# Macaron transformer block: top-1 MoE, multi-head attention, top-1 MoE, with residuals

A Trainium2 kernel in raw Bass, and a series of changes to it. Each change is traced through the code, then its result is given.

Phase 0 normalizes the 4096 tokens in four groups of eight tiles, picks one expert per token, scatters token rows into `disp[0]` by indirect DMA, and runs eight experts whose results go to `x1_dram`. Attention then runs over 16 batches of eight head pairs; `run` issues two leading batches, a device loop and four trailing ones, and each compute engine's `batch` walks eight steps `p` that overlap neighbouring pairs and batches. The phase-1 routing of finished batches is woven into the same steps, with a single row tile, and the phase-1 experts follow into `out`. The engines have separate programs, and in this kernel only semaphore counts order them; two dependent instructions of VectorE, ScalarE or GPSIMD need such counts or an explicit drain too.

## The inputs

The reference program's inputs, by name, type and shape:

~~~text
L0_attn_x: float32 [16, 256, 128]
L0_attn_w_q: float32 [16, 128, 64]
L0_attn_w_k: float32 [16, 128, 64]
L0_attn_w_v: float32 [16, 128, 64]
L0_attn_w_o: float32 [1024, 128]
L0_ffn_gate_weight: float32 [8, 128]
L0_ffn_ln_gamma: float32 [128]
L0_ffn_ln_beta: float32 [128]
L0_ffn_wi: float32 [8, 128, 512]
L0_ffn_wo: float32 [8, 512, 128]
L0_ffn_conf_w1: float32 [64, 128]
L0_ffn_conf_b1: float32 [64]
L0_ffn_conf_w2: float32 [1, 64]
L0_ffn_conf_b2: float32 [1]
L0_ffn_comp_w: float32 [1, 128]
L0_ffn_comp_b: float32 [1]
~~~

## The kernel

This version passes the check below. Parts that the changes do not touch are left out, as marked.

~~~python
import numpy as np
import concourse.bass as bass
from concourse import mybir
from contextlib import ExitStack
F32 = mybir.dt.float32
F32R = mybir.dt.float32r
BF16 = mybir.dt.bfloat16
I32 = mybir.dt.int32
ALU = mybir.AluOpType
ACT = mybir.ActivationFunctionType
AX = mybir.AxisListType
P = 128
D = 128
NB, SEQ = 16, 256
NT = NB * SEQ // P
NH, DK = 16, 64
NPAIR = NH // 2
NE, FF = 8, 512
CAP = 256
SLOTS = NE * CAP
NI = FF // P
GT = 8
NG = NT // GT
BT = SEQ // P
EPS = 1e-5
SCALE = 1.0 / float(np.sqrt(DK))
NOSLOT = 2 * SLOTS
ROW_RES, ROW_ID, ROW_WT, ROW = D, 2 * D, 2 * D + 1, 2 * D + 2
NOTOK = 2 * NT * P
def macaron_kernel(nc, x, w_qT, w_kT, w_v, w_o, gate, gamma, beta, wi, wo, ident_in, before_in, ebase_in, rev_in,
                   noslot_in, tokid_in, empty_in, out):
    ctx = ExitStack()
    with ctx:
        def sb(name, shape, dt=F32):
            return ctx.enter_context(nc.sbuf_tensor(name, shape, dt))
        def sem(name):
            return ctx.enter_context(nc.semaphore(name))
        X = sb("X", [P, NT, D])
        ident = sb("ident", [P, P])
        before = sb("before", [P, P], BF16)
        ones = sb("ones", [P, P], BF16)
        tri_f = sb("tri_f", [P, P])
        ebase = sb("ebase", [P, NE])
        rev = sb("rev", [P, NE])
        noslot = sb("noslot", [P, GT])
        gcol = sb("gcol", [P, 1])
        bcol = sb("bcol", [P, 1])
        gateT = sb("gateT", [P, NE])
        mhalf = sb("mhalf", [P, 2 * GT])
        wqk = sb("wqk", [P, 2 * NPAIR * D])
        wqT, wkT = [wqk[:, i * NPAIR * D:(i + 1) * NPAIR * D].rearrange("p (a d) -> p a d", a=NPAIR) for i in range(2)]
        wv = sb("wv", [P, NH * DK])
        wvh = sb("wvh", [P, NH * DK], F32R)
        wvl = sb("wvl", [P, NH * DK], F32R)
        woh = sb("woh", [P, NPAIR, D], F32R)
        wol = sb("wol", [P, NPAIR, D], F32R)
        ah = sb("ah", [P, NH, D], F32R)
        al = sb("al", [P, NH, D], F32R)
        shared = [sb(f"shared{q}", [P, GT * ROW]) for q in range(NG)]
        class Routing:
            def __init__(self, f, n, ring):
                self.n, self.ring = n, ring
                small = ("mean", "diff", "m2", "var", "rvar", "ratio", "rst", "amul", "lmax",
                         "cmax", "rank", "base", "keep", "den", "rden", "d1", "d2", "d3")
                wide = ("dlt", "exl", "cand", "hotf", "lg", "rkp", "rk", "rsel", "bsel")
# ... lines 66 to 79 left out
            def __call__(self, name, i):
                return self.tiles[name][i if self.ring > 1 else 0]
# ... lines 82 to 100 left out
        def behind(q, k):
            at0 = NI * CAP + k * BT * D
            return shared[q][:, at0:at0 + BT * D].rearrange("p (t d) -> p t d", d=D)
# ... lines 104 to 110 left out
        V = X[:, 0:16, :].rearrange("p (t c) d -> p t (c d)", t=BT)
# ... lines 112 to 122 left out
        SC = [[ctx.enter_context(nc.psum_tensor(f"SC{i}{c}", [P, 512], F32)) for c in range(2)] for i in range(2)]
        PT = [ctx.enter_context(nc.psum_tensor(f"PT{h}", [P, 512], F32)) for h in range(2)]
        PJ = ctx.enter_context(nc.psum_tensor("PJ", [P, 512], F32))
        Z = ctx.enter_context(nc.psum_tensor("Z", [P, 512], F32))
        disp = [nc.dram_tensor(f"disp{f}", [SLOTS, ROW], F32, kind="Internal").ap() for f in range(2)]
        x1_dram = nc.dram_tensor("x1_dram", [NT * P, D], F32, kind="Internal").ap()
# ... lines 129 to 133 left out
        R = []
        for f in range(2):
            R.append({k: sem(f"f{f}_{k}") for k in (
                "stats", "var_ready", "rstd_ready", "norm", "y_done", "tok_done", "tT_ps", "tT_ready", "logit_ps",
                "delta_ready", "exl_ready", "hot_ready", "hots", "rank_ps", "seen_done", "final", "dest_ready",
                "scattered", "first", "x_done", "stored", "logit_read", "rank_read", "aff", "id_set")})
        ein_in, ein_ps, ein_ready = [sem(f"ein_in{i}") for i in range(4)], sem("ein_ps"), sem("ein_ready")
        ew_in = [sem(f"ew_in{e}") for e in range(NE)]
        up_ps, gelu_done, down_ps, eres_ready = sem("up_ps"), sem("gelu_done"), sem("down_ps"), sem("eres_ready")
        eres_out = [sem(f"eres_out{i}") for i in range(2)]
        x1_in = [sem(f"x1_in{i}") for i in range(2)]
        ein_read, ein_hi, ewi_rounded, ewi_split = [sem(k) for k in ("ein_read", "ein_hi", "ewi_rounded", "ewi_split")]
        eid_ready, c_aff = sem("eid_ready"), sem("c_aff")
        c_stats, c_rstd, c_chain = sem("c_stats"), sem("c_rstd"), sem("c_chain")
        ya_ready, x_plus_ya = sem("ya_ready"), sem("x_plus_ya")
        yT_ps, yT_hi, yT_lo = sem("yT_ps"), sem("yT_hi"), sem("yT_lo")
        g_ps, g_hi, g_lo = sem("g_ps"), sem("g_hi"), sem("g_lo")
        v_ps, v_ready = sem("v_ps"), sem("v_ready")
        scores_ps, max_done, bias_ready = sem("scores_ps"), sem("max_done"), sem("bias_ready")
        exp_done, rsum_ready, prob_ready = sem("exp_done"), sem("rsum_ready"), sem("prob_ready")
        pT_ps, pT_even, pT_odd = sem("pT_ps"), sem("pT_even"), sem("pT_odd")
        z_ps, z_ready = sem("z_ps"), sem("z_ready")
        o_ps, oT_ready, o_back_ps, o_added = sem("o_ps"), sem("oT_ready"), sem("o_back_ps"), sem("o_added")
        z_lo, wo_in, wo_hi, wo_lo = sem("z_lo"), sem("wo_in"), sem("wo_hi"), sem("wo_lo")
        block = ctx.enter_context(nc.Block())
        ABANK = [SC[1][0], SC[1][1], PT[0], PT[1]]
        def heads4(t, q):
            return t[:, 8 * (q // 2):8 * (q // 2) + 8, :].rearrange("p (k two) d -> p k two d", two=2)[:, :, q % 2, :]
        def four(bank):
            return bank[:].rearrange("p (k d) -> p k d", k=4)
        def bc(ap, n):
            return ap.unsqueeze(2).to_broadcast([P, ap.shape[1], n])
        N_VAR = 7
        def dve_var(dve, stats, chain_sem, mean, diff, m2, vare, var, base):
            k = base
            nc.vector.tensor_tensor(mean, stats[:, :, 1], stats[:, :, 4], ALU.add).then_inc(chain_sem, 1)
            nc.vector.tensor_tensor(diff, stats[:, :, 1], stats[:, :, 4], ALU.subtract).then_inc(chain_sem, 1)
            nc.vector.tensor_tensor(m2, stats[:, :, 2], stats[:, :, 5], ALU.add).then_inc(chain_sem, 1)
            dve.wait_ge(chain_sem, k + 2)
            nc.vector.scalar_tensor_tensor(diff, diff, 0.25, diff, ALU.mult, ALU.mult).then_inc(chain_sem, 1)
            nc.vector.tensor_scalar(mean, mean, 0.5, None, ALU.mult).then_inc(chain_sem, 1)
            dve.wait_ge(chain_sem, k + 4)
            nc.vector.scalar_tensor_tensor(var, m2, 1.0 / D, diff, ALU.mult, ALU.add).then_inc(chain_sem, 1)
            dve.wait_ge(chain_sem, k + 6)
            nc.vector.tensor_scalar(vare, var, EPS, None, ALU.add).then_inc(chain_sem, 1)
        def is_first(i, n=1):
            return isinstance(i, int) and i < n
        def route_stats(dve, f, i, xs):
            r, s, n = rt[f], R[f], rt[f].n
            for j in range(n):
                ins = nc.vector.bn_stats(r("st", i)[:, j, :], xs[:, j, :])
            ins.then_inc(s["first"], 1)
            dve.wait_ge(s["first"], i + 1)
            b, vars_ = i * (N_VAR + 2), r("vars", i)
            dve_var(dve, r("st", i), s["stats"], r("mean", i)[:], r("diff", i)[:], r("m2", i)[:], vars_[:, 0:n],
                    r("var", i)[:], b)
            dve.wait_ge(s["stats"], b + N_VAR)
            nc.vector.reciprocal(r("rvar", i)[:], vars_[:, 0:n]).then_inc(s["stats"], 1)
            dve.wait_ge(s["stats"], b + N_VAR + 1)
            nc.vector.tensor_tensor(r("ratio", i)[:], r("rvar", i)[:], r("var", i)[:], ALU.mult) \
                .then_inc(s["stats"], 1)
            dve.wait_ge(s["stats"], b + N_VAR + 2)
            nc.vector.tensor_scalar(vars_[:, n:2 * n], r("ratio", i)[:], EPS, None, ALU.add) \
                .then_inc(s["var_ready"], 1)
        def route_rstd(pool, f, i):
            r, s = rt[f], R[f]
            pool.wait_ge(s["var_ready"], i + 1)
            nc.gpsimd.tensor_tensor(r("rstd", i)[:], r("vars", i)[:], mhalf[:, 0:2 * r.n], ALU.pow) \
                .then_inc(s["rstd_ready"], 1)
        def route_norm(dve, f, i, xs, ids):
            r, s, n = rt[f], R[f], rt[f].n
            row = r("row", i)
            mean, rst = r("mean", i), r("rst", i)
            rs, rs2 = r("rstd", i)[:, 0:n], r("rstd", i)[:, n:2 * n]
            amul, cadd = r("amul", i), r("cadd", i)
            dve.wait_ge(s["rstd_ready"], i + 1)
            nc.vector.tensor_tensor(rst[:], rs, rs2, ALU.mult).then_inc(s["norm"], 1)
            nc.vector.tensor_scalar(amul[:], rs, 0.5, 1.0, ALU.mult, ALU.add).then_inc(s["aff"], 1)
            nc.vector.scalar_tensor_tensor(cadd[:], rs, -0.5, mean[:], ALU.mult, ALU.mult).then_inc(s["aff"], 1)
            dve.wait_ge(s["norm"], i + 1)
            if r.ring == 1 and not is_first(i):
                dve.wait_ge(s["scattered"], i * n * 16)
                dve.wait_ge(s["stored"], i * 16)
            for j in range(n):
                ins = nc.vector.tensor_scalar(row[:, j, 0:D], xs[:, j, :], mean[:, j:j + 1], rst[:, j:j + 1],
                                              ALU.subtract, ALU.mult)
            ins.then_inc(s["tok_done"], 1)
            nc.vector.tensor_copy(row[:, :, ROW_ID], ids).then_inc(s["id_set"], 1)
            if f == 0:
                return
            dve.wait_ge(s["aff"], 2 * i + 2)
            for j in range(n):
                ins = nc.vector.tensor_scalar(row[:, j, ROW_RES:ROW_RES + D], xs[:, j, :], amul[:, j:j + 1],
                                              cadd[:, j:j + 1], ALU.mult, ALU.add)
            ins.then_inc(s["x_done"], 1)
        def read_logits(dve, f, i, logits):
            dve.wait_ge(R[f]["logit_ps"], i + 1)
            nc.vector.tensor_copy(rt[f]("lg", i)[:], logits).then_inc(R[f]["logit_read"], 1)
        def route_pick(dve, f, i):
            r, s, n = rt[f], R[f], rt[f].n
            b = i * 4
            lg, cand, hotf = r("lg", i)[:], r("cand", i)[:], r("hotf", i)[:]
            dve.wait_ge(s["logit_read"], i + 1)
            nc.vector.tensor_reduce(r("lmax", i)[:], lg, AX.X, ALU.max).then_inc(s["hots"], 1)
            dve.wait_ge(s["hots"], b + 1)
            nc.vector.tensor_tensor(r("dlt", i)[:], lg, bc(r("lmax", i)[:], NE), ALU.subtract) \
                .then_inc(s["delta_ready"], 1)
            dve.wait_ge(s["delta_ready"], i + 1)
            nc.vector.scalar_tensor_tensor(cand, r("dlt", i)[:], 0.0, rev[:].unsqueeze(1).to_broadcast([P, n, NE]),
                                           ALU.is_ge, ALU.mult).then_inc(s["hots"], 1)
            dve.wait_ge(s["hots"], b + 2)
            nc.vector.tensor_reduce(r("cmax", i)[:], cand, AX.X, ALU.max).then_inc(s["hots"], 1)
            dve.wait_ge(s["hots"], b + 3)
            nc.vector.tensor_tensor(hotf, cand, bc(r("cmax", i)[:], NE), ALU.is_equal).then_inc(s["hots"], 1)
            dve.wait_ge(s["hots"], b + 4)
            nc.vector.tensor_copy(r("hot", i)[:], hotf).then_inc(s["hot_ready"], 1)
        N_FINAL = 11
        def read_ranks(dve, f, i, ranks):
            r, n = rt[f], rt[f].n
            dve.wait_ge(R[f]["rank_ps"], i + 1)
            nc.vector.tensor_copy(r("rkp", i)[:], ranks[:, 0:n, :])
            nc.vector.tensor_copy(r("tot", i)[:], ranks[:, n, :]).then_inc(R[f]["rank_read"], 1)
        def route_final(dve, f, i):
# ... lines 257 to 259 left out
            tt, ts, stt = nc.vector.tensor_tensor, nc.vector.tensor_scalar, nc.vector.scalar_tensor_tensor
            tt(r("bsel", i)[:], hotf, ebase[:].unsqueeze(1).to_broadcast([P, n, NE]), ALU.mult).then_inc(fin, 1)
            dve.wait_ge(s["exl_ready"], i + 1)
            nc.vector.tensor_reduce(r("den", i)[:], r("exl", i)[:], AX.X, ALU.add).then_inc(fin, 1)
            if is_first(i):
                dve.wait_ge(consts, 4)
            else:
                dve.wait_ge(s["seen_done"], i)
            dve.wait_ge(s["rank_read"], i + 1)
            tt(r("rk", i)[:], r("rkp", i)[:], r.seen[:].unsqueeze(1).to_broadcast([P, n, NE]), ALU.add).then_inc(fin, 1)
            dve.wait_ge(fin, b + 3)
            tt(r.seen[:], r("tot", i)[:], r.seen[:], ALU.add).then_inc(s["seen_done"], 1)
            tt(r("rsel", i)[:], r("rk", i)[:], hotf, ALU.mult).then_inc(fin, 1)
            nc.vector.tensor_reduce(r("base", i)[:], r("bsel", i)[:], AX.X, ALU.add).then_inc(fin, 1)
            nc.vector.reciprocal(r("rden", i)[:], r("den", i)[:]).then_inc(fin, 1)
            dve.wait_ge(fin, b + 4)
            nc.vector.tensor_reduce(r("rank", i)[:], r("rsel", i)[:], AX.X, ALU.add).then_inc(fin, 1)
            dve.wait_ge(fin, b + 7)
            ts(r("keep", i)[:], r("rank", i)[:], float(CAP), None, ALU.is_lt).then_inc(fin, 1)
            tt(r("d1", i)[:], r("rank", i)[:], r("base", i)[:], ALU.add).then_inc(fin, 1)
            dve.wait_ge(fin, b + 9)
            tt(r("d2", i)[:], r("d1", i)[:], noslot[:, 0:n], ALU.subtract).then_inc(fin, 1)
            stt(row[:, :, ROW_WT], r("keep", i)[:], 0.5, r("rden", i)[:], ALU.mult, ALU.mult).then_inc(s["id_set"], 1)
            dve.wait_ge(fin, b + 10)
            tt(r("d3", i)[:], r("d2", i)[:], r("keep", i)[:], ALU.mult).then_inc(fin, 1)
            dve.wait_ge(s["id_set"], 2 * i + 2)
            dve.wait_ge(fin, b + 11)
            tt(r("dest", i)[:], r("d3", i)[:], noslot[:, 0:n], ALU.add).then_inc(s["dest_ready"], 1)
        def route_scatter(pool, f, i):
            r, s = rt[f], R[f]
            for j in range(r.n):
                nc.gpsimd.indirect_dma_start(
                    out=disp[f][:, :], out_offset=bass.IndirectOffsetOnAxis(r("dest", i)[:, j:j + 1], 0),
                    in_=r("row", i)[:, j, :], in_offset=None, bounds_check=SLOTS - 1,
                    oob_is_err=False).then_inc(s["scattered"], 16)
# ... lines 295 to 305 left out
        UPS = [[SC[1][0], SC[1][1]], [PT[0], PT[1]]]
        DNS = [PJ, Z]
        def sp_rows(sp, E):
            if E >= 4:
                sp.wait_ge(eres_ready, E - 3)
            e = E % NE
            sp.dma_start(ein[E % 4][:], disp[E // NE][e * CAP:(e + 1) * CAP, :].rearrange("(c p) d -> p c d", p=P)) \
                .then_inc(ein_in[E % 4], 16)
# ... lines 314 to 335 left out
        def pe_expert_down(pe, E):
# ... lines 337 to 343 left out
            ins.then_inc(down_ps, 1)
        def act_expert(act, E):
            for u in range(2):
                act.wait_ge(up_ps, 2 * E + u + 1)
                if u == 0 and E >= 2:
                    act.wait_ge(down_ps, E - 1)
                nc.scalar.activation(ehT[E % 2][:, 2 * u:2 * u + 2, :].rearrange("p i c -> p (i c)"),
                                     UPS[E % 2][u][:], ACT.Gelu).then_inc(gelu_done, 1)
        def dve_expert_in(dve, E):
# ... lines 353 to 355 left out
            nc.vector.tensor_scalar(einT[:], SC[0][E % 2][:, 0:CAP], gcol[:], bcol[:],
                                    ALU.mult, ALU.add).then_inc(ein_read, 1)
            if E >= 2:
                dve.wait_ge(up_ps, 2 * E - 2)
# ... lines 360 to 364 left out
        def dve_expert_out(dve, E):
# ... lines 366 to 374 left out
            ins.then_inc(eres_ready, 1)
        def pool_expert_out(pool, E, target):
            pool.wait_ge(eid_ready, E + 1)
            pool.wait_ge(eres_ready, E + 1)
            for c in range(2):
                nc.gpsimd.indirect_dma_start(
# ... lines 381 to 394 left out
        def sp_experts(sp, f):
            sp.wait_ge(R[f]["scattered"], NT * 16)
            for E in range(NE * f, NE * f + NE):
                sp_rows(sp, E)
# ... lines 399 to 401 left out
        NV = 4 * BT
        VPS = Z[:, SEQ:2 * SEQ]
        HALF = PJ[:, 0:SEQ]
        MIDDLE = {0: ("logit", -2), 2: ("rank", -2), 3: ("o", -1), 4: ("o_back", -1), 5: ("yT", 1), 7: ("tT", -1)}
        PJ_READ = {"g": (g_lo, NPAIR), "rank": (R[1]["rank_read"], 1), "o": (oT_ready, 1), "o_back": (o_added, 1), "yT": (yT_lo, 1),
                   "tT": (R[1]["tT_ready"], 1), "logit": (R[1]["logit_read"], 1)}
        def valid(b):
            return not isinstance(b, int) or 0 <= b < NB
        def at(b, p):
            return b * NPAIR + p
        def run(eng, batch):
            batch(0, 0)
            batch(1, 1)
            with eng.Fori(1, NB // 2 - 1) as k:
                batch(2 * k, 0)
                batch(2 * k + 1, 1)
            batch(NB - 2, 0)
            batch(NB - 1, 1)
            batch(NB, 0)
            batch(NB + 1, 1)
        def seq(b):
            return slice(BT * b, BT * b + BT) if isinstance(b, int) else bass.ds(BT * b, BT)
        def back(b, p, k):
            return (b, p - k) if p >= k else (b - 1, p - k + NPAIR)
        def fwd(b, p):
            return (b, p + 1) if p + 1 < NPAIR else (b + 1, 0)
        @block.sync
        def _(sp):
            for g in range(NG):
                sp.dma_start(X[:, g * GT:(g + 1) * GT, :], xt[:, g * GT:(g + 1) * GT, :]).then_inc(x_in[g], 16)
            def empty_slots(f):
                for q in range(SLOTS // P // 4):
                    sp.dma_start(disp[f][q * 4 * P:(q + 1) * 4 * P, :].rearrange("(r p) d -> p r d", p=P),
                                 empty[:]).then_inc(disp_emptied[f], 16)
# ... lines 436 to 442 left out
            for g in range(NG):
                sp.wait_ge(R[0]["x_done"], g + 1)
                sp.dma_start(x1t[:, g * GT:(g + 1) * GT, :], rt[0]("row", g)[:, :, ROW_RES:ROW_RES + D]) \
                    .then_inc(R[0]["stored"], 16)
# ... lines 447 to 455 left out
            for par in range(2):
                sp.wait_ge(eres_out[par], 16 * NE)
            def load_x1(b, par):
                if not is_first(b, 2):
                    sp.wait_ge(x_plus_ya, b - 1)
                sp.dma_start(x1[par][:], x1t[:, seq(b), :]).then_inc(x1_in[par], 16)
            def batch(b, par):
                if valid(b + 2):
                    load_x1(b + 2, par)
                if valid(b - 1):
                    sp.wait_ge(R[1]["x_done"], b)
                    sp.dma_start(ot[:, seq(b - 1), :], rt[1]("row", 0)[:, :, ROW_RES:ROW_RES + D]) \
                        .then_inc(R[1]["stored"], 16)
            load_x1(0, 0)
            load_x1(1, 1)
            run(sp, batch)
            sp_experts(sp, 1)
            for par in range(2):
                sp.wait_ge(eres_out[par], 32 * NE)
            sp.wait_ge(R[1]["stored"], 16 * NB)
        @block.gpsimd
        def _(pool):
            nc.gpsimd.memset(mhalf[:], -0.5).then_inc(consts, 1)
            nc.gpsimd.memset(ones[:], 1.0).then_inc(consts, 1)
            nc.gpsimd.memset(rt[0].seen[:], 0.0).then_inc(consts, 1)
            nc.gpsimd.memset(rt[1].seen[:], 0.0).then_inc(consts, 1)
            pool.wait_ge(consts, 4)
            def scatter(g):
                pool.wait_ge(R[0]["x_done"], g + 1)
                pool.wait_ge(R[0]["dest_ready"], g + 1)
                route_scatter(pool, 0, g)
            for g in range(NG):
                route_rstd(pool, 0, g)
            pool.wait_ge(disp_emptied[0], 16 * (SLOTS // P // 4))
            for g in range(NG):
                scatter(g)
            pool.wait_ge(wv_hi, 1)
            nc.gpsimd.tensor_tensor(wvl[:], wv[:], wvh[:].bitcast(F32), ALU.subtract).then_inc(wv_lo, 1)
            pool.wait_ge(R[0]["stored"], 16 * NG)
            for e in range(NE):
                pool_expert_out(pool, e, x1_dram[:, :])
            pool.wait_ge(disp_emptied[1], 16 * (SLOTS // P // 4))
            def prep_rstd(b):
                pool.wait_ge(c_chain, N_VAR * (b + 1))
                nc.gpsimd.tensor_tensor(c_rs[:], c_vare[:], mhalf[:, 0:BT], ALU.pow).then_inc(c_rstd, 1)
            def batch(b, par):
                for p in range(NPAIR):
                    zb, zp = back(b, p, 4)
                    if valid(zb):
                        pool.wait_ge(z_ready, at(zb, zp) + 1)
                        nc.gpsimd.tensor_tensor(zl[:, zp, :], zf[zp % 2][:], zh[:, zp, :].bitcast(F32),
                                                ALU.subtract).then_inc(z_lo, 1)
                    pb, pp = back(b, p, 1)
                    if p == 3 and valid(b - 2):
                        pool.wait_ge(R[1]["dest_ready"], b - 1)
                    if valid(pb):
                        pool.wait_ge(rsum_ready, at(pb, pp) + 1)
                        q = pp % 4
                        v = prob[q][:].rearrange("p c h k -> p (c h) k")
                        nc.gpsimd.tensor_tensor(v, v, bc(rsum[q][:], SEQ), ALU.mult).then_inc(prob_ready, 1)
                    if p == 2 and valid(b + 1):
                        prep_rstd(b + 1)
                    if p == 3 and valid(b - 2):
                        route_scatter(pool, 1, 0)
                    if p == 5 and valid(b - 1):
                        route_rstd(pool, 1, b - 1)
            prep_rstd(0)
            run(pool, batch)
            pool.wait_ge(R[1]["stored"], 16 * NB)
            for e in range(NE):
                pool_expert_out(pool, NE + e, out.rearrange("b s d -> (b s) d"))
        @block.scalar
        def _(act):
            for tile, source in ((ident, ident_in), (tri_f, before_in), (tokid, tokid_in), (gcol, gamma), (bcol, beta),
                                 (gateT, gate), (rev, rev_in), (ebase, ebase_in), (noslot, noslot_in)):
                act.dma_start(tile[:], source).then_inc(const_in, 16)
            act.dma_start(empty[:], empty_in).then_inc(empty_in_done, 16)
            act.wait_ge(consts, 4)
            act.wait_ge(const_in, 144)
            def route_tT(f, i, banks, width):
                r, s = rt[f], R[f]
                for k, bank in enumerate(banks):
                    act.wait_ge(s["tT_ps"], len(banks) * i + k + 1)
                    nc.scalar.activation(r("tokT", i)[:].rearrange("p n q -> p (n q)")[:, k * width:(k + 1) * width],
                                         bank[:, 0:width], ACT.Identity, bias=bcol[:], scale=gcol[:]) \
                        .then_inc(s["tT_ready"], 1)
            def route_exp(f, i):
                r, s = rt[f], R[f]
                act.wait_ge(s["delta_ready"], i + 1)
                nc.scalar.activation(r("exl", i)[:], r("dlt", i)[:], ACT.Exp).then_inc(s["exl_ready"], 1)
            def residual(g):
                amul, cadd, row = rt[0]("amul", g), rt[0]("cadd", g), rt[0]("row", g)
                act.wait_ge(R[0]["aff"], 2 * g + 2)
                for j in range(GT):
                    ins = nc.scalar.activation(row[:, j, ROW_RES:ROW_RES + D], X[:, g * GT + j, :], ACT.Identity,
                                               bias=cadd[:, j:j + 1], scale=amul[:, j:j + 1])
                ins.then_inc(R[0]["x_done"], 1)
            for g in range(NG):
                route_tT(0, g, [SC[0][0], SC[0][1]], 512)
                if g:
                    route_exp(0, g - 1)
                residual(g)
            route_exp(0, NG - 1)
            act.wait_ge(watt_in, 48)
            nc.scalar.activation(wvh[:], wv[:], ACT.Copy).then_inc(wv_hi, 1)
            for q in range(4):
                act.wait_ge(a_ps, q + 1)
                nc.scalar.activation(heads4(ah, q), four(ABANK[q]), ACT.Copy).then_inc(a_hi, 1)
            for e in range(NE):
                act.wait_ge(ew_in[e], 32)
                nc.scalar.activation(ewi_hi[e][:], ewi[e], ACT.Copy).then_inc(ewi_rounded, 1)
            act.wait_ge(wo_in, 16)
            nc.scalar.activation(woh[:], wos, ACT.Copy).then_inc(wo_hi, 1)
            for E in range(NE):
                act_expert(act, E)
            def prep_hi(b, par):
                act.wait_ge(yT_ps, b + 1)
                nc.scalar.activation(yTh[par][:], HALF, ACT.Copy).then_inc(yT_hi, 1)
            def g_hi_part(b, p):
                act.wait_ge(g_ps, at(b, p) + 1)
                if not (isinstance(b, int) and at(b, p) < 2):
                    act.wait_ge(scores_ps, 2 * at(b, p) - 2)
                nc.scalar.activation(Gh[p % 2][:], PJ[:], ACT.Copy).then_inc(g_hi, 1)
            def exps(p, c):
                for h in range(2):
                    k = 2 * c + h
                    ins = nc.scalar.activation(
                        prob[p % 4][:, c, h, :], SC[p % 2][c][:, h * SEQ:(h + 1) * SEQ], ACT.Exp,
                        bias=nbias[p % 4][:, k:k + 1], scale=SCALE, accum_out=sums[p % 4][:, k:k + 1])
                ins.then_inc(exp_done, 1)
            def batch(b, par):
                for p in range(NPAIR):
                    zb, zp = back(b, p, 4)
                    if valid(zb):
                        act.wait_ge(z_ps, at(zb, zp) + 1)
                        if not is_first(zb):
                            act.wait_ge(o_ps, zb)
                        if not (isinstance(zb, int) and at(zb, zp) < 2):
                            act.wait_ge(z_lo, at(zb, zp) - 1)
                        nc.scalar.activation(zh[:, zp, :], Z[:, 0:SEQ], ACT.Copy)
                        nc.scalar.activation(zf[zp % 2][:], Z[:, 0:SEQ], ACT.Copy).then_inc(z_ready, 1)
                    nb, np_ = fwd(b, p)
                    if valid(nb):
                        g_hi_part(nb, np_)
                    pb, pp = back(b, p, 1)
                    if valid(pb):
                        act.wait_ge(bias_ready, at(pb, pp) + 1)
                        if not (isinstance(pb, int) and at(pb, pp) < 4):
                            act.wait_ge(pT_ps, 2 * at(pb, pp) - 6)
                        exps(pp, 0)
                    if valid(b):
                        act.wait_ge(v_ps, NV * b + p + 1)
                        nc.scalar.activation(V[:, p % BT, (p // BT) * SEQ:(p // BT + 1) * SEQ], VPS,
                                             ACT.Copy).then_inc(v_ready, 1)
                    if valid(pb):
                        exps(pp, 1)
                    if p == 3 and valid(b - 1):
                        act.wait_ge(o_ps, b)
                        nc.scalar.activation(oT.rearrange("p t d -> p (t d)"), HALF, ACT.Copy).then_inc(oT_ready, 1)
                    if p == 5 and valid(b + 1):
                        prep_hi(b + 1, 1 - par)
                    if p == 7 and valid(b - 1):
                        route_tT(1, b - 1, [HALF], SEQ)
                    tb, tp = back(b, p, 2)
                    if valid(tb):
                        act.wait_ge(pT_ps, 2 * at(tb, tp) + 1)
                        if not (isinstance(tb, int) and at(tb, tp) < 2):
                            act.wait_ge(z_ps, at(tb, tp) - 1)
                        nc.scalar.activation(probT[tp % 2][0].rearrange("p j q -> p (j q)"), PT[0][:],
                                             ACT.Copy).then_inc(pT_even, 1)
                    if p == 1 and valid(b - 2):
                        route_exp(1, b - 2)
            prep_hi(0, 0)
            g_hi_part(0, 0)
            run(act, batch)
            for E in range(NE, 2 * NE):
                act_expert(act, E)
        @block.vector
        def _(dve):
            logits8 = PJ[:, 0:GT * NE].rearrange("p (n e) -> p n e", e=NE)
            ranks8 = Z[:, 0:(GT + 1) * NE].rearrange("p (n e) -> p n e", e=NE)
            def stats(g):
                dve.wait_ge(x_in[g], 16)
                route_stats(dve, 0, g, X[:, g * GT:(g + 1) * GT, :])
            def norm(g):
                route_norm(dve, 0, g, X[:, g * GT:(g + 1) * GT, :], tokid[:, g * GT:(g + 1) * GT])
            def pick(g):
                read_logits(dve, 0, g, logits8)
                route_pick(dve, 0, g)
            def final(g):
                read_ranks(dve, 0, g, ranks8)
                route_final(dve, 0, g)
# ... lines 648 to 665 left out
            def prep_stats(b, par):
                dve.wait_ge(x1_in[par], 8 * (b - par) + 16)
                for j in range(BT):
                    ins = nc.vector.bn_stats(c_st[:, j, :], x1[par][:, j, :])
                ins.then_inc(c_stats, 1)
                dve.wait_ge(c_stats, b + 1)
                dve_var(dve, c_st, c_chain, c_mean[:], c_diff[:], c_m2[:], c_vare[:], c_var_[:],
                        b * N_VAR)
            def prep_norm(b, par):
                dve.wait_ge(c_rstd, b + 1)
                nc.vector.tensor_scalar(c_mul[:], c_rs[:], 1.0, None, ALU.add).then_inc(c_aff, 1)
                nc.vector.scalar_tensor_tensor(c_add[:], c_rs[:], -1.0, c_mean[:], ALU.mult, ALU.mult) \
                    .then_inc(c_aff, 1)
                if not is_first(b):
                    dve.wait_ge(yT_ps, b)
                for j in range(BT):
                    ins = nc.vector.tensor_scalar(ya[:, j, :], x1[par][:, j, :], c_mean[:, j:j + 1],
                                                  c_rs[:, j:j + 1], ALU.subtract, ALU.mult)
                ins.then_inc(ya_ready, 1)
            def prep_x1y(b, par):
                dve.wait_ge(c_aff, 2 * b + 2)
                for j in range(BT):
                    ins = nc.vector.tensor_scalar(x1y[par][:, j, :], x1[par][:, j, :], c_mul[:, j:j + 1],
                                                  c_add[:, j:j + 1], ALU.mult, ALU.add)
                ins.then_inc(x_plus_ya, 1)
            def prep_lo(b, par):
                dve.wait_ge(yT_hi, b + 1)
                nc.vector.tensor_tensor(yTl[par][:], HALF, yTh[par][:].bitcast(F32),
                                        ALU.subtract).then_inc(yT_lo, 1)
            def g_lo_part(b, p):
                dve.wait_ge(g_hi, at(b, p) + 1)
                nc.vector.tensor_tensor(Gl[p % 2][:], PJ[:], Gh[p % 2][:].bitcast(F32), ALU.subtract) \
                    .then_inc(g_lo, 1)
            def batch(b, par):
                for p in range(NPAIR):
                    nb, np_ = fwd(b, p)
                    if valid(nb):
                        g_lo_part(nb, np_)
                    if valid(b):
                        g = at(b, p)
                        for c in range(2):
                            dve.wait_ge(scores_ps, 2 * g + c + 1)
                            ins = nc.vector.tensor_reduce(
                                mx[p % 4][:, 2 * c:2 * c + 2],
                                SC[p % 2][c][:].rearrange("p (h k) -> p h k", h=2), AX.X, ALU.max)
                        ins.then_inc(max_done, 1)
                        dve.wait_ge(max_done, g + 1)
                        nc.vector.tensor_scalar(nbias[p % 4][:], mx[p % 4][:], -SCALE, None,
                                                ALU.mult).then_inc(bias_ready, 1)
                    pb, pp = back(b, p, 1)
                    if valid(pb):
                        dve.wait_ge(exp_done, 2 * at(pb, pp) + 2)
                        if not (isinstance(pb, int) and at(pb, pp) < 4):
                            dve.wait_ge(prob_ready, at(pb, pp) - 3)
                        nc.vector.reciprocal(rsum[pp % 4][:], sums[pp % 4][:]).then_inc(rsum_ready, 1)
                    if p == 3 and valid(b - 2):
                        route_final(dve, 1, b - 2)
                    if p == 3 and valid(b + 1):
                        prep_norm(b + 1, 1 - par)
                    if p == 2 and valid(b - 2):
                        read_ranks(dve, 1, b - 2, PJ[:, 0:(BT + 1) * NE].rearrange("p (n e) -> p n e", e=NE))
                    if p == 4 and valid(b - 1):
                        dve.wait_ge(o_back_ps, b)
                        nc.vector.tensor_tensor(x2, HALF.rearrange("p (t d) -> p t d", d=D),
                                                x1y[1 - par], ALU.add).then_inc(o_added, 1)
                    if p == 5 and valid(b + 1):
                        prep_lo(b + 1, 1 - par)
                    if p == 0 and valid(b - 2):
                        read_logits(dve, 1, b - 2, PJ[:, 0:BT * NE].rearrange("p (n e) -> p n e", e=NE))
                    tb, tp = back(b, p, 2)
                    if valid(tb):
                        dve.wait_ge(pT_ps, 2 * at(tb, tp) + 2)
                        if not (isinstance(tb, int) and at(tb, tp) < 2):
                            dve.wait_ge(z_ps, at(tb, tp) - 1)
                        nc.vector.tensor_copy(probT[tp % 2][1].rearrange("p j q -> p (j q)"),
                                              PT[1][:]).then_inc(pT_odd, 1)
                    if p == 0 and valid(b - 2):
                        route_pick(dve, 1, b - 2)
                    if p == 1 and valid(b + 1):
                        prep_stats(b + 1, 1 - par)
                    if p == 4 and valid(b - 1):
                        dve.wait_ge(o_added, b)
                        route_stats(dve, 1, b - 1, x2)
                    if p == 5 and valid(b + 1):
                        prep_x1y(b + 1, 1 - par)
                    if p == 6 and valid(b - 1):
                        route_norm(dve, 1, b - 1, x2, tokid[:, seq(b - 1)])
            prep_stats(0, 0)
            prep_norm(0, 0)
            prep_x1y(0, 0)
            prep_lo(0, 0)
            g_lo_part(0, 0)
            run(dve, batch)
            experts(1, lambda E: dve_expert_in(dve, E), lambda E: None, lambda E: dve_expert_out(dve, E))
        @block.tensor
        def _(pe):
            pe.wait_ge(const_in, 144)
            pe.wait_ge(consts, 4)
            pe.wait_ge(before_ready, 1)
            r, s = rt[0], R[0]
            def transposes(g):
                pe.wait_ge(s["tok_done"], g + 1)
# ... lines 768 to 783 left out
            def ranks(g):
                pe.wait_ge(s["hot_ready"], g + 1)
                if g:
                    pe.wait_ge(s["rank_read"], g)
                pe_ranks(0, g, Z[:, 0:(GT + 1) * NE].rearrange("p (n e) -> p n e", e=NE)).then_inc(s["rank_ps"], 1)
            transposes(0)
            for g in range(NG):
# ... lines 791 to 815 left out
            def pe_yT(b, par):
                pe.wait_ge(ya_ready, b + 1)
                for j in range(BT):
                    ins = nc.tensor.transpose(PJ[:, j * P:(j + 1) * P], ya[:, j, :], ident[:])
                ins.then_inc(yT_ps, 1)
# ... lines 821 to 895 left out
            def batch(b, par):
                for p in range(NPAIR):
                    nb, np_ = fwd(b, p)
                    if valid(nb):
                        take(b, "g", np_, 0 if p + 1 < NPAIR else 1)
                        pe_g(nb, np_, par if p + 1 < NPAIR else 1 - par)
                    if valid(b):
                        g = at(b, p)
                        pe.wait_ge(g_lo, g + 1)
                        if not (isinstance(b, int) and g < 2):
                            pe.wait_ge(exp_done, 2 * g - 2)
                        for c in range(2):
                            if c == 1:
                                pe_v(b, par, p)
                            for h in range(2):
                                o = SC[p % 2][c][:, h * SEQ:(h + 1) * SEQ]
                                q = slice(h * SEQ + c * P, h * SEQ + (c + 1) * P)
                                nc.tensor.matmul(o, Gh[p % 2][:, q], yTh[par][:], start=True, stop=False)
                                nc.tensor.matmul(o, Gh[p % 2][:, q], yTl[par][:], start=False, stop=False)
                                ins = nc.tensor.matmul(o, Gl[p % 2][:, q], yTh[par][:], start=False, stop=True)
                            ins.then_inc(scores_ps, 1)
                    pe_transpose_probs(b, p, 0)
                    if p in MIDDLE:
                        middle(b, par, p)
                    pe_transpose_probs(b, p, 1)
                    zb, zp = back(b, p, 3)
                    if valid(zb):
                        g = at(zb, zp)
                        pe.wait_ge(pT_even, g + 1)
                        pe.wait_ge(pT_odd, g + 1)
                        pe.wait_ge(v_ready, NV * zb + BT * (zp // 2 + 1))
                        if not valid(b) and zp + zb:
                            pe.wait_ge(z_ready, g)
                        if valid(b):
                            pe.wait_ge(v_ready, NV * b + p + 1)
                        for j in range(2):
                            for h in range(2):
                                ins = nc.tensor.matmul(
                                    Z[DK * h:DK * h + DK, 0:SEQ], V[:, j, (2 * zp + h) * DK:(2 * zp + h + 1) * DK],
                                    probT[zp % 2][h][:, j, :], start=j == 0, stop=j == 1)
                        ins.then_inc(z_ps, 1)
                k, u, db = last[0]
                last[0] = (k, u, db - 1)
# ... lines 939 to 945 left out
_INS = ["x", "w_qT", "w_kT", "w_v", "w_o", "gate", "gamma", "beta", "wi", "wo", "ident", "before", "ebase", "rev",
        "noslot", "tokid", "empty"]
def kernel(**inputs):
# ... lines 949 to 952 left out
    data = {
# ... lines 954 to 965 left out
        "ebase": np.tile(np.arange(NE, dtype=np.float32) * CAP, (P, 1)),
        "rev": np.tile(np.arange(NE, 0, -1, dtype=np.float32), (P, 1)),
# ... lines 968 to 974 left out
    for name in _INS:
        v = np.ascontiguousarray(data[name])
        arrays[f"in_{name}_dram"] = v
        args.append(nc.dram_tensor(f"in_{name}_dram", v.shape, mybir.dt.from_np(v.dtype), kind="ExternalInput").ap())
    out = nc.dram_tensor("out_0_dram", (NB, SEQ, D), F32, kind="ExternalOutput").ap()
# ... lines 980 to 983 left out
~~~

## The check

Each version is built for the chip and then run in the instruction-level simulator with its race detector on. The run must end, and the outputs must be finite and agree with the reference within bounds. A version can fail by a data race (a PSUM bank conflict among them), a semaphore race, a deadlock, NaN or inf, wrong values, a read of memory that it has not written, or a refusal by the build. The simulator fills memory that was never written with NaN and refuses most reads of bytes that still belong to an earlier tile.

## Change 1, to the kernel above

~~~diff
--- before.py
+++ after.py
@@ -462,9 +462,9 @@
             def batch(b, par):
                 if valid(b + 2):
                     load_x1(b + 2, par)
-                if valid(b - 1):
-                    sp.wait_ge(R[1]["x_done"], b)
-                    sp.dma_start(ot[:, seq(b - 1), :], rt[1]("row", 0)[:, :, ROW_RES:ROW_RES + D]) \
+                if valid(b - 2):
+                    sp.wait_ge(R[1]["x_done"], b - 1)
+                    sp.dma_start(ot[:, seq(b - 2), :], rt[1]("row", 0)[:, :, ROW_RES:ROW_RES + D]) \
                         .then_inc(R[1]["stored"], 16)
             load_x1(0, 0)
             load_x1(1, 1)
~~~

The sync engine's `batch` now stores the residual half of `rt[1]("row", 0)` for `b - 2` instead of `b - 1`, waiting for `x_done` to reach `b - 1`. Two things are to be checked: whether the `stored` count that `route_norm` awaits is always reachable before the row is rewritten, and whether `run` still issues exactly `NB` stores, as the last `stored` wait requires.

`rt[1]` has one row tile: SP names `rt[1]("row", 0)` and GPSIMD calls `route_scatter(pool, 1, 0)`. At `p == 6` of VectorE batch `b`, `route_norm` has `i = b - 1` and waits `stored` for `16 * (b - 1)`, the stores of indices 0 to `b - 2`. SP issues the store of `b - 2` in its batch `b` behind two waits. `load_x1(b + 2, par)` needs `x_plus_ya` at `b + 1`, posted by `prep_x1y(b, ...)` at `p == 5` of VectorE batch `b - 1`. The `x_done` count `b - 1` is posted by `route_norm` at `p == 6` of that same batch. Both precede the VectorE step that waits, so the count is reachable and the row is rewritten only after it.

`run` calls batches 0 and 1, six loop trips give 2 to 13, and 14 to 17 follow. `valid(b - 2)` admits 2 to 17, which is 16 stores of indices 0 to 15. They post 16 each, 256 in all, which equals `16 * NB`.

Verdict: it passes the check.

Result: the version passed the check.

## Change 2, to the kernel above

This one passes the check and is taken as given; a later change starts from it.

~~~diff
--- before.py
+++ after.py
@@ -543,18 +543,18 @@
                 r, s = rt[f], R[f]
                 act.wait_ge(s["delta_ready"], i + 1)
                 nc.scalar.activation(r("exl", i)[:], r("dlt", i)[:], ACT.Exp).then_inc(s["exl_ready"], 1)
-            def residual(g):
-                amul, cadd, row = rt[0]("amul", g), rt[0]("cadd", g), rt[0]("row", g)
-                act.wait_ge(R[0]["aff"], 2 * g + 2)
-                for j in range(GT):
-                    ins = nc.scalar.activation(row[:, j, ROW_RES:ROW_RES + D], X[:, g * GT + j, :], ACT.Identity,
+            def residual(f, i, xs):
+                amul, cadd, row = rt[f]("amul", i), rt[f]("cadd", i), rt[f]("row", i)
+                act.wait_ge(R[f]["aff"], 2 * i + 2)
+                for j in range(rt[f].n):
+                    ins = nc.scalar.activation(row[:, j, ROW_RES:ROW_RES + D], xs[:, j, :], ACT.Identity,
                                                bias=cadd[:, j:j + 1], scale=amul[:, j:j + 1])
-                ins.then_inc(R[0]["x_done"], 1)
+                ins.then_inc(R[f]["x_done"], 1)
             for g in range(NG):
                 route_tT(0, g, [SC[0][0], SC[0][1]], 512)
                 if g:
                     route_exp(0, g - 1)
-                residual(g)
+                residual(0, g, X[:, g * GT:(g + 1) * GT, :])
             route_exp(0, NG - 1)
             act.wait_ge(watt_in, 48)
             nc.scalar.activation(wvh[:], wv[:], ACT.Copy).then_inc(wv_hi, 1)
~~~

## Change 3, to the kernel above

~~~diff
--- before.py
+++ after.py
@@ -505,6 +505,8 @@
                         pool.wait_ge(z_ready, at(zb, zp) + 1)
                         nc.gpsimd.tensor_tensor(zl[:, zp, :], zf[zp % 2][:], zh[:, zp, :].bitcast(F32),
                                                 ALU.subtract).then_inc(z_lo, 1)
+                    if p == 6 and valid(b - 1):
+                        route_rstd(pool, 1, b - 1)
                     pb, pp = back(b, p, 1)
                     if p == 3 and valid(b - 2):
                         pool.wait_ge(R[1]["dest_ready"], b - 1)
@@ -517,8 +519,6 @@
                         prep_rstd(b + 1)
                     if p == 3 and valid(b - 2):
                         route_scatter(pool, 1, 0)
-                    if p == 5 and valid(b - 1):
-                        route_rstd(pool, 1, b - 1)
             prep_rstd(0)
             run(pool, batch)
             pool.wait_ge(R[1]["stored"], 16 * NB)
@@ -683,6 +683,8 @@
                                                   c_rs[:, j:j + 1], ALU.subtract, ALU.mult)
                 ins.then_inc(ya_ready, 1)
             def prep_x1y(b, par):
+                if not is_first(b, 2):
+                    dve.wait_ge(o_added, b - 1)
                 dve.wait_ge(c_aff, 2 * b + 2)
                 for j in range(BT):
                     ins = nc.vector.tensor_scalar(x1y[par][:, j, :], x1[par][:, j, :], c_mul[:, j:j + 1],
@@ -743,11 +745,11 @@
                         route_pick(dve, 1, b - 2)
                     if p == 1 and valid(b + 1):
                         prep_stats(b + 1, 1 - par)
-                    if p == 4 and valid(b - 1):
+                    if p == 4 and valid(b + 1):
+                        prep_x1y(b + 1, 1 - par)
+                    if p == 5 and valid(b - 1):
                         dve.wait_ge(o_added, b)
                         route_stats(dve, 1, b - 1, x2)
-                    if p == 5 and valid(b + 1):
-                        prep_x1y(b + 1, 1 - par)
                     if p == 6 and valid(b - 1):
                         route_norm(dve, 1, b - 1, x2, tokid[:, seq(b - 1)])
             prep_stats(0, 0)
~~~

The second-phase `route_rstd` moves to the `p == 6` step, `prep_x1y` moves to `p == 4` with a wait on `o_added`, and `route_stats` moves to `p == 5`. Two things are to be checked: whether `prep_x1y` overwrites `x1y[par]` only after the add that reads it has finished, and whether the `var_ready` and `rstd_ready` waits can all be met in the new order.

In batch `b`, step 4, the add into `x2` reads `x1y[1 - par]` and posts `o_added`. It first runs in batch 1, so the count after batch `b` is `b`. Later in that step `prep_x1y(b + 1, 1 - par)` writes the same buffer. Its argument is `b + 1`, so `dve.wait_ge(o_added, b - 1)` asks for count `b`, this very add, already queued ahead. The wait is skipped only for arguments 0 and 1, issued before any add. `c_aff` was posted by `prep_norm` in step 3. The overwrite follows the finished read.

`route_stats` posts `var_ready` count `b` at step 5, GPSIMD awaits it at step 6, and `route_norm` awaits `rstd_ready` at the end of VectorE's step 6. Up to step 5 VectorE asks `prob_ready` for at most `at(b, 4) - 3`, which is `8b + 1` and is posted at GPSIMD step 1. Before `route_norm`, step 6 asks for `8b + 2`, from GPSIMD step 2, and copies the probabilities of pair `(b, 4)`, which GPSIMD scales at step 5. The scatter that `route_norm` awaits is issued at step 3. No wait points forward, so all are met.

Verdict: it passes the check.

Result: the version passed the check.

## Change 4, on top of change 3

~~~diff
--- before.py
+++ after.py
@@ -745,11 +745,11 @@
                         route_pick(dve, 1, b - 2)
                     if p == 1 and valid(b + 1):
                         prep_stats(b + 1, 1 - par)
-                    if p == 4 and valid(b + 1):
-                        prep_x1y(b + 1, 1 - par)
-                    if p == 5 and valid(b - 1):
+                    if p == 4 and valid(b - 1):
                         dve.wait_ge(o_added, b)
                         route_stats(dve, 1, b - 1, x2)
+                    if p == 5 and valid(b + 1):
+                        prep_x1y(b + 1, 1 - par)
                     if p == 6 and valid(b - 1):
                         route_norm(dve, 1, b - 1, x2, tokid[:, seq(b - 1)])
             prep_stats(0, 0)
~~~

VectorE's `batch` again runs `route_stats` at `p == 4` and `prep_x1y` at `p == 5`, while `route_rstd` stays at `p == 6` and `prep_x1y` keeps its `o_added` wait. Two things are to be checked: whether the `o_added` count awaited in `prep_x1y` is always already issued, and whether `rstd_ready` can arrive from `p == 6` without GPSIMD and VectorE waiting on each other.

The add at step 4 of batch `b` posts `o_added`, bringing it to `b`. In the same step `route_stats` stands behind `dve.wait_ge(o_added, b)`. At step 5 `prep_x1y` is called with `b + 1`, so its own wait is again for `b`. The calls with an argument of 2 or more fall in batches 1 to 14, and each of those has its add, because `valid(b - 1)` is true there. Arguments 0 and 1 skip the wait. The awaited count is always issued earlier on the same engine.

VectorE posts `var_ready` count `b` at step 4 and awaits `rstd_ready` count `b` at the end of step 6. GPSIMD gets to `route_rstd` after `rsum_ready` for pair `(b, 4)`, which VectorE posts in step 5, and after `z_ready` for pair `(b, 2)`, whose odd probabilities VectorE copied in step 4. In the other direction VectorE's step 6 asks `prob_ready` only for `at(b, 5) - 3`, posted at GPSIMD step 2, and copies the probabilities of pair `(b, 4)`, which GPSIMD scales at step 5. Neither engine waits on something the other issues after its own wait, so `rstd_ready` arrives.

Verdict: it passes the check.

Result: the version passed the check.

## Change 5, on top of change 4

~~~diff
--- before.py
+++ after.py
@@ -509,6 +509,7 @@
                         route_rstd(pool, 1, b - 1)
                     pb, pp = back(b, p, 1)
                     if p == 3 and valid(b - 2):
+                        pool.wait_ge(R[1]["x_done"], b - 1)
                         pool.wait_ge(R[1]["dest_ready"], b - 1)
                     if valid(pb):
                         pool.wait_ge(rsum_ready, at(pb, pp) + 1)
@@ -683,8 +684,6 @@
                                                   c_rs[:, j:j + 1], ALU.subtract, ALU.mult)
                 ins.then_inc(ya_ready, 1)
             def prep_x1y(b, par):
-                if not is_first(b, 2):
-                    dve.wait_ge(o_added, b - 1)
                 dve.wait_ge(c_aff, 2 * b + 2)
                 for j in range(BT):
                     ins = nc.vector.tensor_scalar(x1y[par][:, j, :], x1[par][:, j, :], c_mul[:, j:j + 1],
~~~

GPSIMD gains a wait on `R[1]["x_done"]` before its `dest_ready` wait at `p == 3`, and `prep_x1y` loses its own wait on `o_added`. Two things are to be checked: whether another wait holds the `x1y[par]` overwrite until the add that reads it has finished, and whether `x_done` can reach `b - 1` without depending on later GPSIMD work.

At step 4 of batch `b` the add reads `x1y[1 - par]` and posts `o_added` count `b`. Still in step 4, VectorE executes `dve.wait_ge(o_added, b)` in front of `route_stats`, so everything VectorE issues afterwards is held until that add has completed. `prep_x1y(b + 1, 1 - par)` comes in step 5 on the same engine. The removed line, with argument `b + 1`, asked for the same count `b`. Batch 0 writes `x1y[1]` before any add exists. The overwrite stays ordered after the read.

`x_done` count `b - 1` is posted by `route_norm` for index `b - 2`, at step 6 of VectorE batch `b - 1`. That call needs `rstd_ready` at `b - 1`, from GPSIMD batch `b - 1` step 6, and the scatter of index `b - 3`, from GPSIMD batch `b - 1` step 3. Both precede step 3 of GPSIMD batch `b`. The next line awaits `dest_ready` at `b - 1`, which `route_final` posts in VectorE batch `b`, step 3, after that `route_norm`. The added wait asks for an event earlier than one already required.

Verdict: it passes the check.

Result: the version passed the check.

## Change 6, on top of change 3

~~~diff
--- before.py
+++ after.py
@@ -683,8 +683,6 @@
                                                   c_rs[:, j:j + 1], ALU.subtract, ALU.mult)
                 ins.then_inc(ya_ready, 1)
             def prep_x1y(b, par):
-                if not is_first(b, 2):
-                    dve.wait_ge(o_added, b - 1)
                 dve.wait_ge(c_aff, 2 * b + 2)
                 for j in range(BT):
                     ins = nc.vector.tensor_scalar(x1y[par][:, j, :], x1[par][:, j, :], c_mul[:, j:j + 1],
~~~

The wait on `o_added` at the head of `prep_x1y` is removed, with `prep_x1y` at `p == 4` and `route_stats` at `p == 5`. Two things are to be checked: whether the writes of `x1y[par]` are ordered after the completed read by the add into `x2`, and whether `x_plus_ya` releases `load_x1` only after the last read of `x1[par]`.

In batch 1, step 4, VectorE adds `HALF` and `x1y[0]` into `x2` and posts `o_added`. Later in that step `prep_x1y(2, 0)` writes `x1y[0]`. Between them stand the `probT` copy, behind TensorE counts, and `dve.wait_ge(c_aff, 2 * b + 2)`, here for 6, posted by `prep_norm` in step 3. The `max_done` wait of this step, on VectorE's own work, is also ahead of the add. `dve.wait_ge(o_added, b)` comes only in step 5, with `route_stats`. No wait covers the add, so its read of `x1y[0]` and the new write are unordered: a data race.

The Trainium skill's VectorE page says the DRAIN after an operation is no data-visibility fence, but what it measures as stale is read-after-write. This pair is write-after-read with a copy between, so what breaks is the check's rule that the read's completion be awaited.

`x1[par]` is read in steps 1, 3 and 4, and `x_plus_ya` rides on the last of these reads. `load_x1(b + 2, par)` waits for `b + 1`, so that place holds.

Verdict: it fails with a data race.

Result: the version failed with a data race.

~~~text
RaceCondition: Single-core race (core 0)
WRITE(shared2) without proper synchronization with prior op READ(shared2) which is DVE instruction #395, but this WRITE is only synchronized with DVE instructions through #392.
Prior Instruction I-2791 : DVE TensorTensor wait:S[o_back_ps]>=1 out=[dt.float32@shared3_set+1280:[[2064, 128], [1, 256]]] in=[dt.float32@PJ_set:[[512, 128], [1, 256]], dt.float32@shared2_set+1536:[[2064, 128], [1, 256]]] op=AluOpType.add  update:S[o_added]++1
[cut]
~~~

## Change 7, on top of change 2

~~~diff
--- before.py
+++ after.py
@@ -47,6 +47,7 @@
         bcol = sb("bcol", [P, 1])
         gateT = sb("gateT", [P, NE])
         mhalf = sb("mhalf", [P, 2 * GT])
+        spare = sb("spare", [P, 1])
         wqk = sb("wqk", [P, 2 * NPAIR * D])
         wqT, wkT = [wqk[:, i * NPAIR * D:(i + 1) * NPAIR * D].rearrange("p (a d) -> p a d", a=NPAIR) for i in range(2)]
         wv = sb("wv", [P, NH * DK])
@@ -154,6 +155,7 @@
         pT_ps, pT_even, pT_odd = sem("pT_ps"), sem("pT_even"), sem("pT_odd")
         z_ps, z_ready = sem("z_ps"), sem("z_ready")
         o_ps, oT_ready, o_back_ps, o_added = sem("o_ps"), sem("oT_ready"), sem("o_back_ps"), sem("o_added")
+        table_loaded = sem("table_loaded")
         z_lo, wo_in, wo_hi, wo_lo = sem("z_lo"), sem("wo_in"), sem("wo_hi"), sem("wo_lo")
         block = ctx.enter_context(nc.Block())
         ABANK = [SC[1][0], SC[1][1], PT[0], PT[1]]
@@ -219,13 +221,6 @@
                                               ALU.subtract, ALU.mult)
             ins.then_inc(s["tok_done"], 1)
             nc.vector.tensor_copy(row[:, :, ROW_ID], ids).then_inc(s["id_set"], 1)
-            if f == 0:
-                return
-            dve.wait_ge(s["aff"], 2 * i + 2)
-            for j in range(n):
-                ins = nc.vector.tensor_scalar(row[:, j, ROW_RES:ROW_RES + D], xs[:, j, :], amul[:, j:j + 1],
-                                              cadd[:, j:j + 1], ALU.mult, ALU.add)
-            ins.then_inc(s["x_done"], 1)
         def read_logits(dve, f, i, logits):
             dve.wait_ge(R[f]["logit_ps"], i + 1)
             nc.vector.tensor_copy(rt[f]("lg", i)[:], logits).then_inc(R[f]["logit_read"], 1)
@@ -462,9 +457,9 @@
             def batch(b, par):
                 if valid(b + 2):
                     load_x1(b + 2, par)
-                if valid(b - 1):
-                    sp.wait_ge(R[1]["x_done"], b)
-                    sp.dma_start(ot[:, seq(b - 1), :], rt[1]("row", 0)[:, :, ROW_RES:ROW_RES + D]) \
+                if valid(b - 2):
+                    sp.wait_ge(R[1]["x_done"], b - 1)
+                    sp.dma_start(ot[:, seq(b - 2), :], rt[1]("row", 0)[:, :, ROW_RES:ROW_RES + D]) \
                         .then_inc(R[1]["stored"], 16)
             load_x1(0, 0)
             load_x1(1, 1)
@@ -505,8 +500,11 @@
                         pool.wait_ge(z_ready, at(zb, zp) + 1)
                         nc.gpsimd.tensor_tensor(zl[:, zp, :], zf[zp % 2][:], zh[:, zp, :].bitcast(F32),
                                                 ALU.subtract).then_inc(z_lo, 1)
+                    if p == 6 and valid(b - 1):
+                        route_rstd(pool, 1, b - 1)
                     pb, pp = back(b, p, 1)
                     if p == 3 and valid(b - 2):
+                        pool.wait_ge(R[1]["x_done"], b - 1)
                         pool.wait_ge(R[1]["dest_ready"], b - 1)
                     if valid(pb):
                         pool.wait_ge(rsum_ready, at(pb, pp) + 1)
@@ -517,8 +515,6 @@
                         prep_rstd(b + 1)
                     if p == 3 and valid(b - 2):
                         route_scatter(pool, 1, 0)
-                    if p == 5 and valid(b - 1):
-                        route_rstd(pool, 1, b - 1)
             prep_rstd(0)
             run(pool, batch)
             pool.wait_ge(R[1]["stored"], 16 * NB)
@@ -531,6 +527,11 @@
                 act.dma_start(tile[:], source).then_inc(const_in, 16)
             act.dma_start(empty[:], empty_in).then_inc(empty_in_done, 16)
             act.wait_ge(consts, 4)
+            def load_exp_table(k):
+                if k > 1:
+                    act.wait_ge(table_loaded, k - 1)
+                nc.scalar.activation(spare[:], mhalf[:, 0:1], ACT.Exp).then_inc(table_loaded, 1)
+            load_exp_table(1)
             act.wait_ge(const_in, 144)
             def route_tT(f, i, banks, width):
                 r, s = rt[f], R[f]
@@ -609,6 +610,8 @@
                                              ACT.Copy).then_inc(v_ready, 1)
                     if valid(pb):
                         exps(pp, 1)
+                    if p == 3 and valid(b - 2):
+                        residual(1, b - 2, x2)
                     if p == 3 and valid(b - 1):
                         act.wait_ge(o_ps, b)
                         nc.scalar.activation(oT.rearrange("p t d -> p (t d)"), HALF, ACT.Copy).then_inc(oT_ready, 1)
@@ -625,6 +628,7 @@
                                              ACT.Copy).then_inc(pT_even, 1)
                     if p == 1 and valid(b - 2):
                         route_exp(1, b - 2)
+            load_exp_table(2)
             prep_hi(0, 0)
             g_hi_part(0, 0)
             run(act, batch)
@@ -683,6 +687,8 @@
                                                   c_rs[:, j:j + 1], ALU.subtract, ALU.mult)
                 ins.then_inc(ya_ready, 1)
             def prep_x1y(b, par):
+                if not is_first(b, 2):
+                    dve.wait_ge(o_added, b - 1)
                 dve.wait_ge(c_aff, 2 * b + 2)
                 for j in range(BT):
                     ins = nc.vector.tensor_scalar(x1y[par][:, j, :], x1[par][:, j, :], c_mul[:, j:j + 1],
~~~

The second-phase residual moves from VectorE to ScalarE one batch later, the store and `route_rstd` are rescheduled, waits on `x_done` and `o_added` are added, and two `Exp` calls write `spare`. Two things are to be checked: whether `x2`, `amul` and `cadd` stay unchanged until `residual` has read them, and whether `row` is free when `residual` writes it and complete when scattered and stored.

`residual(1, b - 2, x2)` runs at ScalarE step 3; its `aff` wait covers `amul` and `cadd`, posted after `x2` was finished. The next add into `x2`, at VectorE step 4, waits `o_back_ps`. `PJ_READ` puts the copy posting `oT_ready` between `o` and `o_back`, and that copy follows the residual in a queue the Trainium skill's PSUM page calls strict FIFO. The next `amul` and `cadd` follow `rstd_ready` at `b`, posted at GPSIMD step 6, past its step-3 wait for `x_done` at `b - 1`. The inputs stay unchanged.

`route_norm` for `b - 2` waits `scattered` and `stored` before VectorE's `route_pick`, whose `delta_ready` ScalarE awaits in `route_exp` at step 1. The row is free at step 3. The scatter awaits `x_done` and `dest_ready`, and SP awaits `x_done`, all at `b - 1`, so the row is complete. ScalarE reaches the residual past `bias_ready` of pair `(b, 2)`, `pT_ps` of pair `(b - 1, 6)` and the `v_ps` of step 3, none of which needs GPSIMD work after that wait.

The second `Exp` into `spare` awaits `table_loaded` at 1.

Verdict: it passes the check.

Result: the version passed the check.
